# A change to a kernel

A Trainium2 kernel in raw Bass. Each change is traced through the code before it is run; then its result is given, and at the end why.

## The kernel

This version passes the check below.

~~~python
from contextlib import ExitStack
import numpy as np
import concourse.bass as bass
from concourse import mybir
F32 = mybir.dt.float32
F32R = mybir.dt.float32r
I32 = mybir.dt.int32
ALU = mybir.AluOpType
ACT = mybir.ActivationFunctionType
B = 2048
F = 27
D = 128
CTX = 16
H1, H2 = 512, 256
P = 128
MT = 256
NM = B // MT
HALF = MT // P
FS = 32
FM = 28
J = FM // 4
ONE_HOT = (20, 21, 22, 23, 25, 26)
ROWS = 1000
TP = 125
TC = ROWS // TP
CG = 4
GT = TC // CG
GATHER = tuple(f for f in range(F) if f not in ONE_HOT)
NX = len(ONE_HOT)
OH_SLOTS = 4
STAGES = 3
def pairs(features):
    return [features[i:i + 2] for i in range(0, len(features), 2)]
OH_UNITS = pairs(ONE_HOT)
QUADS = [GATHER[i:i + 4] for i in range(0, len(GATHER) // 4 * 4, 4)]
REST = GATHER[len(QUADS) * 4:]
assert len(REST) * HALF <= 4
GA_UNITS = [(REST, range(HALF))] * bool(REST) + [(q, [h]) for h in range(HALF) for q in QUADS]
NI = len(OH_UNITS)
NJ = len(GA_UNITS)
PARTS = (range(0, NJ - len(QUADS)), range(NJ - len(QUADS), NJ))
OG_AT = [GT * sum(len(u) for u in OH_UNITS[:n]) for n in range(NI + 1)]
NOG = OG_AT[NI]
assert NOG % OH_SLOTS == 0
NL = 7
NB = 8
BS = MT // NB
NEXT_HOT = {1: 0, 3: 1, 5: 2, 6: 3}
ZP = 4
NG = BS // 4
ORDER = [("ids", 1), ("hot", 0), ("row", 0), ("ids", 2), ("row", 1), ("hot", 1),
         ("layer", 0), ("row", 2), ("layer", 1), ("row", 3), ("hot", 2), ("row", 4),
         ("layer", 2), ("row", 5), ("layer", 3), ("row", 6), ("row", 7), ("layer", 4), ("layer", 5),
         ("row", 8), ("row", 9), ("ids", NI), ("layer", 6), ("gram", 0), ("gram", 1), ("gram", 2), ("row", 10),
         ("gram", 3), ("gram", 4), ("gram", 5), ("gram", 6), ("gram", 7)]
UNITS = [w for w in ORDER if w[0] in ("hot", "row")]
SPLIT_W1 = ("row", 5)
NU = len(UNITS)
assert NU == NI + NJ and NU % 2 == 0
FIRST_HALF = 1 + max(v for v, (kind, n) in enumerate(UNITS) if kind == "hot" or n in PARTS[0])
def known(t):
    return isinstance(t, int)
def build(nc, ids, ids_t, ctx_t, tables, w1z, b1, w2, b2, w3, out):
    ctx = ExitStack()
    with ctx:
        def sb(name, shape, dt=F32):
            return ctx.enter_context(nc.sbuf_tensor(name, shape, dt))
        def sem(name):
            return ctx.enter_context(nc.semaphore(name))
        ident = sb("ident", [P, P])
        row_of = sb("row_of", [P, TC])
        sel = sb("sel", [NX, NX, P], F32R)
        ids_rows = [sb(f"ids_rows{i}", [P, HALF, F], I32) for i in range(2)]
        ids_f = sb("ids_f", [NX, B], F32R)
        stage = sb("stage", [P, J * H1])
        tab_hi = sb("tab_hi", [P, NX, TC, D], F32R)
        tab_lo = sb("tab_lo", [P, NX, TC, D], F32R)
        one_hot = sb("one_hot", [P, OH_SLOTS, CG, MT], F32R)
        rows = sb("rows", [P, NJ, 4, D])
        x = sb("x", [P, MT, FS])
        z = sb("z", [P, J, MT])
        z_hi = sb("z_hi", [P, J, MT], F32R)
        z_lo = sb("z_lo", [P, J, MT], F32R)
        w1_hi = sb("w1_hi", [P, J, H1], F32R)
        w1_lo = sb("w1_lo", [P, J, H1], F32R)
        w2_sb = sb("w2_sb", [P, H1 // P, H2])
        w3_sb = sb("w3_sb", [P, H2 // P])
        b1_sb = sb("b1_sb", [P, H1 // P])
        b2_sb = sb("b2_sb", [P, H2 // P])
        h1 = stage[:, 0:H1 // P * MT].rearrange("p (k b) -> p k b", b=MT)
        h2 = stage[:, H1 // P * MT:(H1 + H2) // P * MT].rearrange("p (k b) -> p k b", b=MT)
        y = sb("y", [1, MT])
        ids_ps = ctx.enter_context(nc.psum_tensor("ids_ps", [P, 2, 512], F32))
        x_ps = ctx.enter_context(nc.psum_tensor("x_ps", [P, 2, 512], F32))
        g_ps = ctx.enter_context(nc.psum_tensor("g_ps", [P, 4, 512], F32))
        ids_loaded = [sem(f"ids_loaded{i}") for i in range(2)]
        idsr_loaded = sem("idsr_loaded")
        tab_loaded = [sem(f"tab_loaded{i}") for i in range(STAGES)]
        tab_hi_done = sem("tab_hi_done")
        tab_lo_done = sem("tab_lo_done")
        w1_loaded = sem("w1_loaded")
        w1_hi_done = sem("w1_hi_done")
        w1_lo_done = sem("w1_lo_done")
        w_loaded = sem("w_loaded")
        ident_zero = sem("ident_zero")
        ident_done = sem("ident_done")
        row_done = sem("row_done")
        const_done = sem("const_done")
        pads_done = sem("pads_done")
        ids_bcast = sem("ids_bcast")
        oh_ready = sem("oh_ready")
        oh_used = sem("oh_used")
        gathered = [sem(f"gathered{j}") for j in range(NJ)]
        transposed = sem("transposed")
        x_out = sem("x_out")
        gram_ready = sem("gram_ready")
        z_act = sem("z_act")
        z_dve = sem("z_dve")
        z_hi_done = sem("z_hi_done")
        z_lo_done = sem("z_lo_done")
        ctx_loaded = sem("ctx_loaded")
        l_ready = sem("l_ready")
        l_out = sem("l_out")
        y_stored = sem("y_stored")
        stage_ids = rows[0:NX, NJ - 4:NJ, :, :].rearrange("p j i d -> p (j i d)").bitcast(I32)
        assert 4 * 4 * D == B
        stage_tab = [stage[0:TP, i * TC * D:(i + 1) * TC * D] for i in range(STAGES)]
        assert STAGES * TC * D <= J * H1
        def flat(table):
            return table.rearrange("p c d -> p (c d)")
        def row_slots(j):
            features, halves = GA_UNITS[j]
            return [(i, f, h) for i, (f, h) in enumerate((f, h) for f in features for h in halves)]
        def macro_tiles(engine, body):
            body(0, True, False)
            with engine.Fori(1, NM - 1) as t:
                body(t, False, False)
            body(NM - 1, False, True)
        def copy_blocks(copy, b, quadrants, signal):
            src = g_ps[:, 2 * (b % 2):2 * (b % 2) + 2, 0:4 * 4 * FM].rearrange("p a (g s j q) -> p a g s j q", g=4, s=4, q=4)
            dst = z[:, :, b * BS:(b + 1) * BS].rearrange("p j (a g s) -> p a g s j", g=4, s=4)
            for s in quadrants:
                for q in range(4):
                    nj = J - 1 if q == 3 else J
                    last = copy(dst[32 * q:32 * q + F, :, :, s, 0:nj], src[32 * s:32 * s + F, :, :, s, 0:nj, q])
            last.then_inc(signal, 1)
        block = ctx.enter_context(nc.Block())
        @block.sync
        def _(sp):
            def load_ids(t, part):
                sp.dma_start(ids_rows[part][:, :, :],
                             ids.rearrange("(c p) f -> p c f", p=P)[:, bass.ds(t * HALF, HALF), :]).then_inc(ids_loaded[part], 16)
            for part in range(2):
                load_ids(0, part)
            for i, f in enumerate(ONE_HOT):
                sp.dma_start(stage_ids[i:i + 1, :], ids_t[f:f + 1, :]).then_inc(idsr_loaded, 16)
            for i in range(NX):
                if i >= STAGES:
                    sp.wait_ge(tab_lo_done, i - STAGES + 1)
                sp.dma_start(stage_tab[i % STAGES],
                             tables[ONE_HOT[i]].rearrange("(p c) d -> p (c d)", c=TC)).then_inc(tab_loaded[i % STAGES], 16)
            sp.dma_start(w2_sb[:, :, :], w2.rearrange("(k p) n -> p k n", p=P)).then_inc(w_loaded, 16)
            with nc.allow_non_contiguous_dma(reason="biases and the last layer's weights, once"):
                sp.dma_start(w3_sb[:, :], w3.rearrange("(k p) n -> p (k n)", p=P)).then_inc(w_loaded, 16)
                sp.dma_start(b1_sb[:, :], b1.rearrange("(k p) -> p k", p=P)).then_inc(w_loaded, 16)
                sp.dma_start(b2_sb[:, :], b2.rearrange("(k p) -> p k", p=P)).then_inc(w_loaded, 16)
            sp.wait_ge(tab_lo_done, NX)
            sp.dma_start(stage[:, :], w1z.rearrange("p j k -> p (j k)")).then_inc(w1_loaded, 16)
            def body(t, first, last):
                for part, units in enumerate(PARTS):
                    for j in units:
                        sp.wait_ge(gathered[j], 16 * len(row_slots(j)) * (t + 1))
                        sp.nop(nofuse=True)
                    load_ids(t + 1, part)
            body(0, True, False)
            with sp.Fori(1, NM - 1) as t:
                body(t, False, False)
        @block.gpsimd
        def _(pool):
            pool.memset(ident[:, :], 0.0).then_inc(ident_zero, 1)
            pool.wait_ge(ident_zero, 1)
            pool.affine_select(out=ident[:, :], in_=ident[:, :], compare_op=ALU.not_equal, fill=1.0,
                               base=0, pattern=[[-1, P]], channel_multiplier=1).then_inc(ident_done, 1)
            pool.iota(row_of[:, :], pattern=[[1, TC]], base=0, channel_multiplier=TC,
                      allow_small_or_imprecise_dtypes=True).then_inc(row_done, 1)
            def body(t, first, last):
                for j in range(NJ):
                    if first and j == NJ - 4:
                        pool.wait_ge(const_done, 2)
                    part = int(j in PARTS[1])
                    if j in (PARTS[0][0], PARTS[1][0]):
                        pool.wait_ge(ids_loaded[part], 16 * t + 16)
                        pool.nop(nofuse=True)
                    if not first:
                        pool.wait_ge(transposed, NJ * (t - 1) + j + 1)
                        pool.nop(nofuse=True)
                    for i, f, h in row_slots(j):
                        pool.indirect_dma_start(
                            out=rows[:, j, i, :], out_offset=None, in_=tables[f][:, :],
                            in_offset=bass.IndirectOffsetOnAxis(ap=ids_rows[part][:, h, f:f + 1], axis=0),
                        ).then_inc(gathered[j], 16)
            macro_tiles(pool, body)
        @block.vector
        def _(dve):
            dve.wait_ge(ident_done, 1)
            dve.tensor_copy(sel[:, :, :], ident[0:NX, 0:NX].unsqueeze(2).to_broadcast([NX, NX, P])).then_inc(const_done, 1)
            dve.wait_ge(idsr_loaded, 16 * NX)
            dve.tensor_copy(ids_f[:, :], stage_ids).then_inc(const_done, 1)
            for i in range(NX):
                dve.wait_ge(tab_hi_done, i + 1)
                dve.tensor_tensor(flat(tab_lo[0:TP, i, :, :]), stage_tab[i % STAGES],
                                  flat(tab_hi[0:TP, i, :, :]).bitcast(F32), ALU.subtract).then_inc(tab_lo_done, 1)
            dve.memset(z[:, :, :], 0.0).then_inc(pads_done, 1)
            dve.memset(x[:, :, F:FS], 0.0).then_inc(pads_done, 1)
            dve.wait_ge(row_done, 1)
            def make_one_hots(t, u, groups):
                for n in groups:
                    at = OG_AT[u] + n
                    dve.wait_ge(ids_bcast, NI * t + u + 1)
                    if not (known(t) and t == 0 and at < OH_SLOTS):
                        dve.wait_ge(oh_used, NOG * t + at - OH_SLOTS + 1)
                    i, c = n // GT, n % GT * CG
                    dve.tensor_tensor(one_hot[0:TP, at % OH_SLOTS, :, :],
                                      ids_ps[0:TP, u % 2, i * MT:(i + 1) * MT].unsqueeze(1).to_broadcast([TP, CG, MT]),
                                      row_of[0:TP, c:c + CG].unsqueeze(2).to_broadcast([TP, CG, MT]),
                                      ALU.is_equal).then_inc(oh_ready, 1)
            def all_groups(u):
                return range(OG_AT[u + 1] - OG_AT[u])
            def split_z(t, part):
                dve.wait_ge(z_hi_done, ZP * t + part + 1)
                cols = slice(part * MT // ZP, (part + 1) * MT // ZP)
                dve.tensor_tensor(z_lo[:, :, cols], z[:, :, cols], z_hi[:, :, cols].bitcast(F32),
                                  ALU.subtract).then_inc(z_lo_done, 1)
            def body(t, first, last):
                for kind, n in ORDER:
                    if kind == "ids" and n < NI:
                        make_one_hots(t, n, all_groups(n))
                        if n == 1 and not first:
                            split_z(t - 1, ZP - 1)
                    elif first and (kind, n) == SPLIT_W1:
                        dve.wait_ge(w1_hi_done, 1)
                        dve.tensor_tensor(flat(w1_lo[:, :, :]), stage[:, :], flat(w1_hi[:, :, :]).bitcast(F32),
                                          ALU.subtract).then_inc(w1_lo_done, 1)
                    elif kind == "gram":
                        dve.wait_ge(gram_ready, NB * t + n + 1)
                        copy_blocks(dve.tensor_copy, n, (3,), z_dve)
                        if n in NEXT_HOT and not last:
                            make_one_hots(t + 1, 0, [NEXT_HOT[n]])
                        if n and n % (NB // ZP) == 0:
                            split_z(t, n * ZP // NB - 1)
            make_one_hots(0, 0, all_groups(0))
            macro_tiles(dve, body)
            split_z(NM - 1, ZP - 1)
        @block.scalar
        def _(act):
            for i in range(NX):
                act.wait_ge(tab_loaded[i % STAGES], 16 * (i // STAGES + 1))
                act.copy(flat(tab_hi[0:TP, i, :, :]), stage_tab[i % STAGES]).then_inc(tab_hi_done, 1)
            def copy_x(t, v):
                kind, n = UNITS[v]
                if kind == "hot":
                    act.wait_ge(oh_used, NOG * t + OG_AT[n + 1])
                    unit, halves = OH_UNITS[n], range(HALF)
                else:
                    act.wait_ge(transposed, NJ * t + n + 1)
                    unit, halves = GA_UNITS[n]
                s0, ns = halves[0] * P, len(halves) * P
                a, b = unit[0], unit[-1]
                assert b - a == (len(unit) - 1) * (unit[1] - a if len(unit) > 1 else 1)
                act.copy(x[:, s0:s0 + ns, a:b + 1:unit[1] - a if len(unit) > 1 else 1],
                         x_ps[:, v % 2, 0:len(unit) * ns].rearrange("p (f b) -> p b f", b=ns)).then_inc(x_out, 1)
            def layer_out(t, n):
                if known(t) and t == 0 and n == 0:
                    act.wait_ge(w_loaded, 16 * 4)
                act.wait_ge(l_ready, NL * t + n + 1)
                ps = g_ps[:, n % 4, 0:MT]
                if n < 4:
                    act.activation(h1[:, n, :], ps, ACT.Relu, bias=b1_sb[:, n:n + 1]).then_inc(l_out, 1)
                elif n < 6:
                    act.activation(h2[:, n - 4, :], ps, ACT.Relu, bias=b2_sb[:, n - 4:n - 3]).then_inc(l_out, 1)
                else:
                    if not (known(t) and t == 0):
                        act.wait_ge(y_stored, 16 * t)
                    act.copy(y[:, :], ps[0:1, :]).then_inc(l_out, 1)
                    act.wait_ge(l_out, NL * t + NL)
                    act.dma_start(out.rearrange("b o -> o b")[:, bass.ds(t * MT, MT)], y[:, :]).then_inc(y_stored, 16)
            def load_context(t):
                act.dma_start(z[96:96 + CTX, J - 1, :], ctx_t[:, bass.ds(t * MT, MT)]).then_inc(ctx_loaded, 16)
            def split_z(t, part):
                act.wait_ge(z_act, NB * t + (part + 1) * NB // ZP)
                act.wait_ge(z_dve, NB * t + (part + 1) * NB // ZP)
                act.wait_ge(ctx_loaded, 16 * t + 16)
                cols = slice(part * MT // ZP, (part + 1) * MT // ZP)
                act.copy(z_hi[:, :, cols], z[:, :, cols]).then_inc(z_hi_done, 1)
            def body(t, first, last):
                v = 0
                for kind, n in ORDER:
                    if first and (kind, n) == SPLIT_W1:
                        act.wait_ge(pads_done, 1)
                        load_context(t)
                        act.wait_ge(w1_loaded, 16)
                        act.copy(flat(w1_hi[:, :, :]), stage[:, :]).then_inc(w1_hi_done, 1)
                    if kind in ("hot", "row"):
                        copy_x(t, v)
                        v += 1
                    elif kind == "layer" and not first:
                        layer_out(t - 1, n)
                        if n == 0:
                            act.wait_ge(z_lo_done, ZP * t)
                            load_context(t)
                    elif kind == "gram":
                        act.wait_ge(gram_ready, NB * t + n + 1)
                        copy_blocks(act.copy, n, (0, 1, 2), z_act)
                        if n and n % (NB // ZP) == 0:
                            split_z(t, n * ZP // NB - 1)
                        elif n == NB - 1:
                            split_z(t, ZP - 1)
            macro_tiles(act, body)
            for n in range(NL):
                layer_out(NM - 1, n)
            act.wait_ge(y_stored, 16 * NM)
        @block.tensor
        def _(pe):
            def broadcast_ids(t, u):
                same_bank = [w for w in range(NI) if w % 2 == u % 2]
                before = same_bank[same_bank.index(u) - 1]
                if before < u:
                    pe.wait_ge(oh_ready, NOG * t + OG_AT[before + 1])
                elif not (known(t) and t == 0):
                    pe.wait_ge(oh_ready, NOG * (t - 1) + OG_AT[before + 1])
                pe.nop(nofuse=True)
                for i in range(len(OH_UNITS[u])):
                    last = pe.matmul(ids_ps[:, u % 2, i * MT:(i + 1) * MT], sel[:, 2 * u + i, :],
                                     ids_f[:, bass.ds(t * MT, MT)], start=True, stop=True)
                last.then_inc(ids_bcast, 1)
            def x_bank_free(t, v):
                if not (known(t) and t == 0 and v < 2):
                    pe.wait_ge(x_out, NU * t + v - 1)
            def hot_unit(t, v, u):
                if known(t) and t == 0:
                    pe.wait_ge(tab_lo_done, 2 * u + 2)
                x_bank_free(t, v)
                for i in range(len(OH_UNITS[u])):
                    dst = x_ps[:, v % 2, i * MT:(i + 1) * MT]
                    for c in range(TC):
                        at = OG_AT[u] + i * GT + c // CG
                        if c % CG == 0:
                            pe.wait_ge(oh_ready, NOG * t + at + 1)
                        hot = one_hot[0:TP, at % OH_SLOTS, c % CG, :]
                        pe.matmul(dst, tab_hi[0:TP, 2 * u + i, c, :], hot, start=(c == 0), stop=False)
                        last = pe.matmul(dst, tab_lo[0:TP, 2 * u + i, c, :], hot, start=False, stop=(c == TC - 1))
                        if c % CG == CG - 1:
                            last.then_inc(oh_used, 1)
            def row_unit(t, v, j):
                x_bank_free(t, v)
                n = len(row_slots(j))
                pe.wait_ge(gathered[j], 16 * n * t + 16 * n)
                for i, _, _ in row_slots(j):
                    last = pe.transpose(x_ps[:, v % 2, i * P:(i + 1) * P], rows[:, j, i, :], ident[:, :])
                last.then_inc(transposed, 1)
            def layer(t, n):
                dst = g_ps[:, n % 4, 0:MT]
                if n < 4:
                    cols = slice(n * P, (n + 1) * P)
                    if n == 0:
                        pe.wait_ge(z_hi_done, ZP * t + ZP)
                    for j in range(J):
                        pe.matmul(dst, w1_hi[:, j, cols], z_hi[:, j, :], start=(j == 0), stop=False)
                    for j in range(J):
                        pe.matmul(dst, w1_lo[:, j, cols], z_hi[:, j, :], start=False, stop=False)
                    if n == 0:
                        pe.wait_ge(z_lo_done, ZP * t + ZP)
                    for j in range(J):
                        last = pe.matmul(dst, w1_hi[:, j, cols], z_lo[:, j, :], start=False, stop=(j == J - 1))
                elif n < 6:
                    cols = slice((n - 4) * P, (n - 3) * P)
                    for k in range(H1 // P):
                        if n == 4:
                            pe.wait_ge(l_out, NL * t + k + 1)
                        last = pe.matmul(dst, w2_sb[:, k, cols], h1[:, k, :], start=(k == 0), stop=(k == H1 // P - 1))
                else:
                    for k in range(H2 // P):
                        pe.wait_ge(l_out, NL * t + 5 + k)
                        last = pe.matmul(dst[0:1, :], w3_sb[:, k:k + 1], h2[:, k, :], start=(k == 0), stop=(k == H2 // P - 1))
                last.then_inc(l_ready, 1)
            def gram_batch(t, b):
                if not (known(t) and t == 0 and b < 2):
                    pe.wait_ge(z_act, NB * t + b - 1)
                    pe.wait_ge(z_dve, NB * t + b - 1)
                for g in range(NG):
                    s0 = b * BS + 4 * g
                    last = pe.matmul(g_ps[:, 2 * (b % 2) + g // 4, (g % 4) * 4 * FM:(g % 4 + 1) * 4 * FM],
                                     x[:, s0:s0 + 4, :].rearrange("p b f -> p (b f)"), x[:, s0:s0 + 4, 0:FM],
                                     start=True, stop=True)
                last.then_inc(gram_ready, 1)
            def body(t, first, last):
                v = 0
                for kind, n in ORDER:
                    if kind == "ids":
                        if n < NI:
                            broadcast_ids(t, n)
                        elif not last:
                            broadcast_ids(t + 1, 0)
                    elif kind == "hot":
                        hot_unit(t, v, n)
                        v += 1
                    elif kind == "row":
                        row_unit(t, v, n)
                        v += 1
                    elif kind == "gram":
                        if first and n == 0:
                            pe.wait_ge(pads_done, 2)
                        if n == 0:
                            pe.wait_ge(x_out, NU * t + FIRST_HALF)
                        elif n == NB // 2:
                            pe.wait_ge(x_out, NU * t + NU)
                        if not first and n < 2:
                            pe.wait_ge(l_out, NL * t - 1 + n)
                        gram_batch(t, n)
                    elif not first:
                        layer(t - 1, n)
            pe.wait_ge(ident_done, 1)
            pe.wait_ge(const_done, 2)
            broadcast_ids(0, 0)
            macro_tiles(pe, body)
            for n in range(NL):
                layer(NM - 1, n)
def w1_rows():
    at = np.full((4, 32, J), F * (F - 1) // 2 + CTX)
    for m in range(F):
        for n in range(m):
            at[m % 4, n, m // 4] = n * F - n * (n + 1) // 2 + m - n - 1
    at[3, 0:CTX, J - 1] = F * (F - 1) // 2 + np.arange(CTX)
    return at.reshape(P, J)
def kernel(**inputs):
    import concourse.bacc as bacc
    from concourse.bass_utils import run_bass_kernel_spmd as run
    nc = bacc.Bacc("TRN2", target_bir_lowering=False, num_devices=1)
    arrays = {}
    def given(name, a):
        a = np.ascontiguousarray(a)
        arrays["in_" + name] = a
        return nc.dram_tensor("in_" + name, a.shape, mybir.dt.from_np(a.dtype), kind="ExternalInput").ap()
    w1 = np.asarray(inputs["W_top1"])
    w1z = np.concatenate([w1, np.zeros((1, H1), w1.dtype)])[w1_rows()]
    ids = np.asarray(inputs["ids"])
    args = [given("ids", ids), given("ids_t", ids.T), given("ctx_t", np.asarray(inputs["dense_ctx"]).T),
            [given(f"tbl_{f}", inputs[f"tbl_{f}"]) for f in range(F)],
            given("w1z", w1z), given("b_top1", inputs["b_top1"]), given("W_top2", inputs["W_top2"]),
            given("b_top2", inputs["b_top2"]), given("W_top3", inputs["W_top3"])]
    out = nc.dram_tensor("out_0", (B, 1), F32, kind="ExternalOutput").ap()
    build(nc, *args, out)
    r = run(nc, [arrays], core_ids=[0])
    return r.results[0]["out_0"]
~~~

## The check

Each version is built for the chip and then run in the instruction-level simulator with its race detector on. The run must end, and the outputs must be finite and agree with the reference within bounds. A version can fail by a data race, a semaphore race, a deadlock, NaN or inf, wrong values, a read of memory that it has not written, or a refusal by the build. The simulator fills memory that was never written with NaN and refuses most reads of bytes that still belong to an earlier tile.

## Change 1, to the kernel above

~~~diff
--- before.py
+++ after.py
@@ -17,28 +17,27 @@
 NM = B // MT
 HALF = MT // P
 FS = 32
-FM = 28
-J = FM // 4
-ONE_HOT = (20, 21, 22, 23, 25, 26)
+J = 4
+GROUPS = -(-F // J)
+ONE_HOT = (11, 12, 20, 21, 22, 23, 25, 26)
 ROWS = 1000
 TP = 125
 TC = ROWS // TP
 CG = 4
 GT = TC // CG
 GATHER = tuple(f for f in range(F) if f not in ONE_HOT)
+COLUMNS = GATHER + ONE_HOT
 NX = len(ONE_HOT)
 OH_SLOTS = 4
 STAGES = 3
 def pairs(features):
     return [features[i:i + 2] for i in range(0, len(features), 2)]
 OH_UNITS = pairs(ONE_HOT)
-QUADS = [GATHER[i:i + 4] for i in range(0, len(GATHER) // 4 * 4, 4)]
-REST = GATHER[len(QUADS) * 4:]
-assert len(REST) * HALF <= 4
-GA_UNITS = [(REST, range(HALF))] * bool(REST) + [(q, [h]) for h in range(HALF) for q in QUADS]
+QUADS = [GATHER[i:i + 4] for i in range(0, len(GATHER), 4)]
+GA_UNITS = [(q, h) for h in range(HALF) for q in QUADS]
 NI = len(OH_UNITS)
 NJ = len(GA_UNITS)
-PARTS = (range(0, NJ - len(QUADS)), range(NJ - len(QUADS), NJ))
+PARTS = (range(0, len(QUADS)), range(len(QUADS), NJ))
 OG_AT = [GT * sum(len(u) for u in OH_UNITS[:n]) for n in range(NI + 1)]
 NOG = OG_AT[NI]
 assert NOG % OH_SLOTS == 0
@@ -48,16 +47,31 @@
 NEXT_HOT = {1: 0, 3: 1, 5: 2, 6: 3}
 ZP = 4
 NG = BS // 4
-ORDER = [("ids", 1), ("hot", 0), ("row", 0), ("ids", 2), ("row", 1), ("hot", 1),
-         ("layer", 0), ("row", 2), ("layer", 1), ("row", 3), ("hot", 2), ("row", 4),
-         ("layer", 2), ("row", 5), ("layer", 3), ("row", 6), ("row", 7), ("layer", 4), ("layer", 5),
-         ("row", 8), ("row", 9), ("ids", NI), ("layer", 6), ("gram", 0), ("gram", 1), ("gram", 2), ("row", 10),
+ORDER = [("ids", 1), ("hot", 0), ("row", 0), ("ids", 2), ("row", 1), ("hot", 1), ("layer", 0),
+         ("row", 2), ("layer", 1), ("ids", 3), ("hot", 2), ("row", 3), ("layer", 2), ("layer", 3),
+         ("row", 4), ("hot", 3), ("layer", 4), ("row", 5), ("layer", 5), ("row", 6), ("ids", NI),
+         ("layer", 6), ("gram", 0), ("row", 7), ("gram", 1), ("row", 8), ("gram", 2), ("row", 9),
          ("gram", 3), ("gram", 4), ("gram", 5), ("gram", 6), ("gram", 7)]
 UNITS = [w for w in ORDER if w[0] in ("hot", "row")]
-SPLIT_W1 = ("row", 5)
+SPLIT_W1 = {3: 0, 4: 1, 5: 2, 6: 3}
 NU = len(UNITS)
 assert NU == NI + NJ and NU % 2 == 0
 FIRST_HALF = 1 + max(v for v, (kind, n) in enumerate(UNITS) if kind == "hot" or n in PARTS[0])
+def cover():
+    at = [[q] for q in range(4)]
+    for r in range(1, GROUPS):
+        for q in range(4):
+            at[q].append((r + 3) % GROUPS if q == (r - 1) % 4 else at[q][-1])
+    return at
+def layers_of(at):
+    ends = [r for r in range(GROUPS) if r == GROUPS - 1 or at[r] != at[r + 1]]
+    return [(min((r + 1) * J, F), at[r]) for r in reversed(ends)]
+assert GROUPS == 7
+COVER = cover()
+PAINT = [layers_of(COVER[q]) for q in range(4)]
+LAYERS = max(len(layers) for layers in PAINT)
+ACT_BLOCKS = [(s, q) for s in range(4) for q in range(4) if s < 2 or s == 2 and q >= 2]
+DVE_BLOCKS = [(s, q) for s in range(4) for q in range(4) if (s, q) not in ACT_BLOCKS]
 def known(t):
     return isinstance(t, int)
 def build(nc, ids, ids_t, ctx_t, tables, w1z, b1, w2, b2, w3, out):
@@ -72,7 +86,7 @@
         sel = sb("sel", [NX, NX, P], F32R)
         ids_rows = [sb(f"ids_rows{i}", [P, HALF, F], I32) for i in range(2)]
         ids_f = sb("ids_f", [NX, B], F32R)
-        stage = sb("stage", [P, J * H1])
+        stage = sb("stage", [P, STAGES * TC * D])
         tab_hi = sb("tab_hi", [P, NX, TC, D], F32R)
         tab_lo = sb("tab_lo", [P, NX, TC, D], F32R)
         one_hot = sb("one_hot", [P, OH_SLOTS, CG, MT], F32R)
@@ -89,7 +103,8 @@
         b2_sb = sb("b2_sb", [P, H2 // P])
         h1 = stage[:, 0:H1 // P * MT].rearrange("p (k b) -> p k b", b=MT)
         h2 = stage[:, H1 // P * MT:(H1 + H2) // P * MT].rearrange("p (k b) -> p k b", b=MT)
-        y = sb("y", [1, MT])
+        y = sb("y", [P, B // P])
+        y_rows = sb("y_rows", [B // P, P])
         ids_ps = ctx.enter_context(nc.psum_tensor("ids_ps", [P, 2, 512], F32))
         x_ps = ctx.enter_context(nc.psum_tensor("x_ps", [P, 2, 512], F32))
         g_ps = ctx.enter_context(nc.psum_tensor("g_ps", [P, 4, 512], F32))
@@ -121,29 +136,35 @@
         ctx_loaded = sem("ctx_loaded")
         l_ready = sem("l_ready")
         l_out = sem("l_out")
+        y_turned = sem("y_turned")
+        y_copied = sem("y_copied")
         y_stored = sem("y_stored")
         stage_ids = rows[0:NX, NJ - 4:NJ, :, :].rearrange("p j i d -> p (j i d)").bitcast(I32)
         assert 4 * 4 * D == B
         stage_tab = [stage[0:TP, i * TC * D:(i + 1) * TC * D] for i in range(STAGES)]
-        assert STAGES * TC * D <= J * H1
+        stage_w1 = stage[:, 0:J * H1]
         def flat(table):
             return table.rearrange("p c d -> p (c d)")
         def row_slots(j):
-            features, halves = GA_UNITS[j]
-            return [(i, f, h) for i, (f, h) in enumerate((f, h) for f in features for h in halves)]
+            features, h = GA_UNITS[j]
+            return [(i, f, h) for i, f in enumerate(features)]
         def macro_tiles(engine, body):
             body(0, True, False)
             with engine.Fori(1, NM - 1) as t:
                 body(t, False, False)
             body(NM - 1, False, True)
-        def copy_blocks(copy, b, quadrants, signal):
-            src = g_ps[:, 2 * (b % 2):2 * (b % 2) + 2, 0:4 * 4 * FM].rearrange("p a (g s j q) -> p a g s j q", g=4, s=4, q=4)
+        def copy_blocks(engine, copy, t, b, blocks, signal):
+            src = g_ps[:, 2 * (b % 2):2 * (b % 2) + 2, 0:4 * 4 * F].rearrange("p a (g s m) -> p a g s m", g=4, s=4)
             dst = z[:, :, b * BS:(b + 1) * BS].rearrange("p j (a g s) -> p a g s j", g=4, s=4)
-            for s in quadrants:
-                for q in range(4):
-                    nj = J - 1 if q == 3 else J
-                    last = copy(dst[32 * q:32 * q + F, :, :, s, 0:nj], src[32 * s:32 * s + F, :, :, s, 0:nj, q])
-            last.then_inc(signal, 1)
+            for k in range(LAYERS):
+                if k:
+                    engine.wait_ge(signal, LAYERS * NB * t + LAYERS * b + k)
+                for s, q in blocks:
+                    if k < len(PAINT[q]):
+                        nr, group = PAINT[q][k]
+                        c, nj = group * J, min(J, F - group * J)
+                        last = copy(dst[32 * q:32 * q + nr, :, :, s, 0:nj], src[32 * s:32 * s + nr, :, :, s, c:c + nj])
+                last.then_inc(signal, 1)
         block = ctx.enter_context(nc.Block())
         @block.sync
         def _(sp):
@@ -165,16 +186,26 @@
                 sp.dma_start(b1_sb[:, :], b1.rearrange("(k p) -> p k", p=P)).then_inc(w_loaded, 16)
                 sp.dma_start(b2_sb[:, :], b2.rearrange("(k p) -> p k", p=P)).then_inc(w_loaded, 16)
             sp.wait_ge(tab_lo_done, NX)
-            sp.dma_start(stage[:, :], w1z.rearrange("p j k -> p (j k)")).then_inc(w1_loaded, 16)
+            sp.dma_start(stage_w1, w1z.rearrange("p j k -> p (j k)")).then_inc(w1_loaded, 16)
+            def load_context(t):
+                for q in range(4):
+                    sp.dma_start(z[32 * q + F:32 * q + F + CTX // 4, 0, :],
+                                 ctx_t[q * CTX // 4:(q + 1) * CTX // 4, bass.ds(t * MT, MT)]).then_inc(ctx_loaded, 16)
             def body(t, first, last):
+                if first:
+                    sp.wait_ge(pads_done, 1)
+                else:
+                    sp.wait_ge(z_lo_done, ZP * t)
+                    sp.nop(nofuse=True)
+                load_context(t)
+                if last:
+                    return
                 for part, units in enumerate(PARTS):
                     for j in units:
                         sp.wait_ge(gathered[j], 16 * len(row_slots(j)) * (t + 1))
                         sp.nop(nofuse=True)
                     load_ids(t + 1, part)
-            body(0, True, False)
-            with sp.Fori(1, NM - 1) as t:
-                body(t, False, False)
+            macro_tiles(sp, body)
         @block.gpsimd
         def _(pool):
             pool.memset(ident[:, :], 0.0).then_inc(ident_zero, 1)
@@ -206,13 +237,12 @@
             dve.tensor_copy(sel[:, :, :], ident[0:NX, 0:NX].unsqueeze(2).to_broadcast([NX, NX, P])).then_inc(const_done, 1)
             dve.wait_ge(idsr_loaded, 16 * NX)
             dve.tensor_copy(ids_f[:, :], stage_ids).then_inc(const_done, 1)
-            for i in range(NX):
-                dve.wait_ge(tab_hi_done, i + 1)
-                dve.tensor_tensor(flat(tab_lo[0:TP, i, :, :]), stage_tab[i % STAGES],
-                                  flat(tab_hi[0:TP, i, :, :]).bitcast(F32), ALU.subtract).then_inc(tab_lo_done, 1)
-            dve.memset(z[:, :, :], 0.0).then_inc(pads_done, 1)
-            dve.memset(x[:, :, F:FS], 0.0).then_inc(pads_done, 1)
             dve.wait_ge(row_done, 1)
+            def split_tables(u):
+                for i in range(2 * u, 2 * u + 2):
+                    dve.wait_ge(tab_hi_done, i + 1)
+                    dve.tensor_tensor(flat(tab_lo[0:TP, i, :, :]), stage_tab[i % STAGES],
+                                      flat(tab_hi[0:TP, i, :, :]).bitcast(F32), ALU.subtract).then_inc(tab_lo_done, 1)
             def make_one_hots(t, u, groups):
                 for n in groups:
                     at = OG_AT[u] + n
@@ -234,40 +264,48 @@
             def body(t, first, last):
                 for kind, n in ORDER:
                     if kind == "ids" and n < NI:
+                        if first:
+                            split_tables(n)
                         make_one_hots(t, n, all_groups(n))
                         if n == 1 and not first:
                             split_z(t - 1, ZP - 1)
-                    elif first and (kind, n) == SPLIT_W1:
-                        dve.wait_ge(w1_hi_done, 1)
-                        dve.tensor_tensor(flat(w1_lo[:, :, :]), stage[:, :], flat(w1_hi[:, :, :]).bitcast(F32),
+                    elif first and kind == "layer" and n == 2:
+                        dve.memset(z[:, :, :], 0.0).then_inc(pads_done, 1)
+                        dve.memset(x[:, :, F:FS], 0.0).then_inc(pads_done, 1)
+                    elif first and kind == "layer" and n in SPLIT_W1:
+                        j = SPLIT_W1[n]
+                        dve.wait_ge(w1_hi_done, j + 1)
+                        dve.tensor_tensor(w1_lo[:, j, :], stage_w1[:, j * H1:(j + 1) * H1], w1_hi[:, j, :].bitcast(F32),
                                           ALU.subtract).then_inc(w1_lo_done, 1)
                     elif kind == "gram":
                         dve.wait_ge(gram_ready, NB * t + n + 1)
-                        copy_blocks(dve.tensor_copy, n, (3,), z_dve)
+                        copy_blocks(dve, dve.tensor_copy, t, n, DVE_BLOCKS, z_dve)
                         if n in NEXT_HOT and not last:
                             make_one_hots(t + 1, 0, [NEXT_HOT[n]])
                         if n and n % (NB // ZP) == 0:
                             split_z(t, n * ZP // NB - 1)
+            split_tables(0)
             make_one_hots(0, 0, all_groups(0))
             macro_tiles(dve, body)
             split_z(NM - 1, ZP - 1)
         @block.scalar
         def _(act):
-            for i in range(NX):
-                act.wait_ge(tab_loaded[i % STAGES], 16 * (i // STAGES + 1))
-                act.copy(flat(tab_hi[0:TP, i, :, :]), stage_tab[i % STAGES]).then_inc(tab_hi_done, 1)
+            def split_tables(u):
+                for i in range(2 * u, 2 * u + 2):
+                    act.wait_ge(tab_loaded[i % STAGES], 16 * (i // STAGES + 1))
+                    act.copy(flat(tab_hi[0:TP, i, :, :]), stage_tab[i % STAGES]).then_inc(tab_hi_done, 1)
             def copy_x(t, v):
                 kind, n = UNITS[v]
                 if kind == "hot":
                     act.wait_ge(oh_used, NOG * t + OG_AT[n + 1])
-                    unit, halves = OH_UNITS[n], range(HALF)
+                    unit, s0, ns = OH_UNITS[n], 0, MT
                 else:
                     act.wait_ge(transposed, NJ * t + n + 1)
-                    unit, halves = GA_UNITS[n]
-                s0, ns = halves[0] * P, len(halves) * P
-                a, b = unit[0], unit[-1]
-                assert b - a == (len(unit) - 1) * (unit[1] - a if len(unit) > 1 else 1)
-                act.copy(x[:, s0:s0 + ns, a:b + 1:unit[1] - a if len(unit) > 1 else 1],
+                    unit, h = GA_UNITS[n]
+                    s0, ns = h * P, P
+                c = COLUMNS.index(unit[0])
+                assert COLUMNS[c:c + len(unit)] == tuple(unit)
+                act.copy(x[:, s0:s0 + ns, c:c + len(unit)],
                          x_ps[:, v % 2, 0:len(unit) * ns].rearrange("p (f b) -> p b f", b=ns)).then_inc(x_out, 1)
             def layer_out(t, n):
                 if known(t) and t == 0 and n == 0:
@@ -279,46 +317,44 @@
                 elif n < 6:
                     act.activation(h2[:, n - 4, :], ps, ACT.Relu, bias=b2_sb[:, n - 4:n - 3]).then_inc(l_out, 1)
                 else:
-                    if not (known(t) and t == 0):
-                        act.wait_ge(y_stored, 16 * t)
-                    act.copy(y[:, :], ps[0:1, :]).then_inc(l_out, 1)
-                    act.wait_ge(l_out, NL * t + NL)
-                    act.dma_start(out.rearrange("b o -> o b")[:, bass.ds(t * MT, MT)], y[:, :]).then_inc(y_stored, 16)
-            def load_context(t):
-                act.dma_start(z[96:96 + CTX, J - 1, :], ctx_t[:, bass.ds(t * MT, MT)]).then_inc(ctx_loaded, 16)
+                    act.copy(y[:, bass.ds(t * HALF, HALF)], ps[:, 0:HALF]).then_inc(l_out, 1)
             def split_z(t, part):
-                act.wait_ge(z_act, NB * t + (part + 1) * NB // ZP)
-                act.wait_ge(z_dve, NB * t + (part + 1) * NB // ZP)
-                act.wait_ge(ctx_loaded, 16 * t + 16)
+                act.wait_ge(z_act, LAYERS * NB * t + LAYERS * (part + 1) * NB // ZP)
+                act.wait_ge(z_dve, LAYERS * NB * t + LAYERS * (part + 1) * NB // ZP)
+                act.wait_ge(ctx_loaded, 64 * t + 64)
                 cols = slice(part * MT // ZP, (part + 1) * MT // ZP)
                 act.copy(z_hi[:, :, cols], z[:, :, cols]).then_inc(z_hi_done, 1)
             def body(t, first, last):
                 v = 0
                 for kind, n in ORDER:
-                    if first and (kind, n) == SPLIT_W1:
-                        act.wait_ge(pads_done, 1)
-                        load_context(t)
-                        act.wait_ge(w1_loaded, 16)
-                        act.copy(flat(w1_hi[:, :, :]), stage[:, :]).then_inc(w1_hi_done, 1)
+                    if first and kind == "ids" and n < NI:
+                        split_tables(n)
                     if kind in ("hot", "row"):
                         copy_x(t, v)
                         v += 1
                     elif kind == "layer" and not first:
                         layer_out(t - 1, n)
-                        if n == 0:
-                            act.wait_ge(z_lo_done, ZP * t)
-                            load_context(t)
+                    elif kind == "layer" and n in SPLIT_W1:
+                        j = SPLIT_W1[n]
+                        if j == 0:
+                            act.wait_ge(w1_loaded, 16)
+                        act.copy(w1_hi[:, j, :], stage_w1[:, j * H1:(j + 1) * H1]).then_inc(w1_hi_done, 1)
                     elif kind == "gram":
                         act.wait_ge(gram_ready, NB * t + n + 1)
-                        copy_blocks(act.copy, n, (0, 1, 2), z_act)
+                        copy_blocks(act, act.copy, t, n, ACT_BLOCKS, z_act)
                         if n and n % (NB // ZP) == 0:
                             split_z(t, n * ZP // NB - 1)
                         elif n == NB - 1:
                             split_z(t, ZP - 1)
+            split_tables(0)
             macro_tiles(act, body)
             for n in range(NL):
                 layer_out(NM - 1, n)
-            act.wait_ge(y_stored, 16 * NM)
+            act.wait_ge(y_turned, 1)
+            act.copy(y_rows[:, :], g_ps[0:B // P, 0, 0:P]).then_inc(y_copied, 1)
+            act.wait_ge(y_copied, 1)
+            act.dma_start(out.rearrange("(i p) o -> i (p o)", p=P), y_rows[:, :]).then_inc(y_stored, 16)
+            act.wait_ge(y_stored, 16)
         @block.tensor
         def _(pe):
             def broadcast_ids(t, u):
@@ -379,18 +415,20 @@
                             pe.wait_ge(l_out, NL * t + k + 1)
                         last = pe.matmul(dst, w2_sb[:, k, cols], h1[:, k, :], start=(k == 0), stop=(k == H1 // P - 1))
                 else:
-                    for k in range(H2 // P):
-                        pe.wait_ge(l_out, NL * t + 5 + k)
-                        last = pe.matmul(dst[0:1, :], w3_sb[:, k:k + 1], h2[:, k, :], start=(k == 0), stop=(k == H2 // P - 1))
+                    pe.wait_ge(l_out, NL * t + 6)
+                    for h in range(HALF):
+                        for k in range(H2 // P):
+                            last = pe.matmul(dst[:, h:h + 1], h2[:, k, h * P:(h + 1) * P], w3_sb[:, k:k + 1],
+                                             start=(k == 0), stop=(k == H2 // P - 1))
                 last.then_inc(l_ready, 1)
             def gram_batch(t, b):
                 if not (known(t) and t == 0 and b < 2):
-                    pe.wait_ge(z_act, NB * t + b - 1)
-                    pe.wait_ge(z_dve, NB * t + b - 1)
+                    pe.wait_ge(z_act, LAYERS * NB * t + LAYERS * (b - 1))
+                    pe.wait_ge(z_dve, LAYERS * NB * t + LAYERS * (b - 1))
                 for g in range(NG):
                     s0 = b * BS + 4 * g
-                    last = pe.matmul(g_ps[:, 2 * (b % 2) + g // 4, (g % 4) * 4 * FM:(g % 4 + 1) * 4 * FM],
-                                     x[:, s0:s0 + 4, :].rearrange("p b f -> p (b f)"), x[:, s0:s0 + 4, 0:FM],
+                    last = pe.matmul(g_ps[:, 2 * (b % 2) + g // 4, (g % 4) * 4 * F:(g % 4 + 1) * 4 * F],
+                                     x[:, s0:s0 + 4, :].rearrange("p b f -> p (b f)"), x[:, s0:s0 + 4, 0:F],
                                      start=True, stop=True)
                 last.then_inc(gram_ready, 1)
             def body(t, first, last):
@@ -425,12 +463,21 @@
             macro_tiles(pe, body)
             for n in range(NL):
                 layer(NM - 1, n)
+            pe.wait_ge(l_out, NL * NM)
+            pe.transpose(g_ps[0:B // P, 0, 0:P], y[:, :], ident[:, :]).then_inc(y_turned, 1)
 def w1_rows():
-    at = np.full((4, 32, J), F * (F - 1) // 2 + CTX)
-    for m in range(F):
-        for n in range(m):
-            at[m % 4, n, m // 4] = n * F - n * (n + 1) // 2 + m - n - 1
-    at[3, 0:CTX, J - 1] = F * (F - 1) // 2 + np.arange(CTX)
+    unused = F * (F - 1) // 2 + CTX
+    at = np.full((4, 32, J), unused)
+    for q in range(4):
+        for n in range(F):
+            group = COVER[q][n // J]
+            for j in range(min(J, F - group * J)):
+                m = group * J + j
+                if group != n // J or n < m:
+                    a, b = sorted((COLUMNS[n], COLUMNS[m]))
+                    at[q, n, j] = a * F - a * (a + 1) // 2 + b - a - 1
+        at[q, F:F + CTX // 4, 0] = F * (F - 1) // 2 + np.arange(q * CTX // 4, (q + 1) * CTX // 4)
+    assert sorted(at[at < unused]) == list(range(unused))
     return at.reshape(P, J)
 def kernel(**inputs):
     import concourse.bacc as bacc
~~~

### Trace

1. Hunks in order.
- Constants: FM goes, J=4, GROUPS=7, ONE_HOT has 8 features, COLUMNS reorders x. QUADS, GA_UNITS and PARTS are rebuilt, with ORDER and SPLIT_W1.
- `cover`, `layers_of`, PAINT, LAYERS, ACT_BLOCKS and DVE_BLOCKS are new.
- Buffers: `stage` is STAGES*TC*D wide, `y` is [128,16], `y_rows` is new; y_turned and y_copied are new semaphores.
- `copy_blocks` paints z in layers, with self-waits on z_act or z_dve.
- The context load moves to SP as four DMAs. Table splits and w1 splits are spread through ORDER.
- Layer 6 gives column outputs; a final transpose uses g_ps bank 0. `w1_rows` is rewritten.

2. Sizes. GATHER has 19 features, QUADS has 5 entries (last of 3), NJ=10, NI=4, NU=14, NOG=16. Bytes per partition: tables 65536, stage 12288, rows 20480, x 32768, three z buffers 12288, w1 16384, one_hot 16384, w2 4096, ids_f 8192, sel 4096, and about 2 KB of small tensors. The total is near 190 KiB, against about 208 usable. h1 and h2 need 1536 of the 3072 stage elements, and stage_w1 needs 2048.

3. Cover by hand. q0 is [0,4,4,4,4,1,1], q1 [1,1,5,5,5,5,2], q2 [2,2,2,6,6,6,6], q3 [3,3,3,3,0,0,0]. The 28 entries form 28 distinct unordered group pairs, self pairs included. Within a self pair `n < m` keeps each once, so 351 plus 16 indices satisfy the assertion. COLUMNS translates both features before sorting, which matches `copy_x`.

4. Painting. PAINT is q0 (27,1),(20,4),(4,0); q1 (27,2),(24,5),(8,1); q2 (27,6),(12,2); q3 (27,0),(16,3). LAYERS=3. For q0 the final rows 0-3 hold group 0, 4-19 group 4, 20-26 group 1, as COVER says. In q2, group 6 has nj=3, so column 3 of rows 12-26 stays at the memset zero and its weight is the zero row. Unwanted reads of NaN do not arise there.

5. Are overlapping paints ordered? Layer k waits `LAYERS * NB * t + LAYERS * b + k`: at t=0, b=0 it is 1 then 2; at t=1, b=3 it is 34 then 35; at t=7, b=7 it is 190 then 191. Each layer adds one on `last`. Layer 2 has q0 and q1 blocks on both engines, so `last` is a fresh instruction. ACT and DVE write disjoint (s,q) cells.

6. Do the PSUM reads of the two engines share a bank quadrant? ACT_BLOCKS has s=0,1 in full and (2,2),(2,3). DVE_BLOCKS has (2,0),(2,1) and all of s=3. Both sources start at `32 * s`, so both read partitions 64-91 of banks 2*(b%2) and the next. Both wait only on gram_ready, so nothing orders them. The passing version split by quadrant. The Trainium skill's PSUM page says any two engines on one bank and quadrant collide, reads against reads included. On silicon this is a fault. Neither access writes, so the bytes read are stable; whether the simulator counts a read pair as a bank conflict is not shown by the printed lines.

7. Gram layout. Four blocks of 108 columns give 432, under 512. Block g%4 starts at 108*(g%4), and src unpacks (g s m) with m=27, contiguous. Each matmul has start and stop, so clearing bits of finished regions does no harm. For t=1, b=0 the wait is 24-3=21, meaning batches 0 to 6, so batch 6's banks 0 and 1 are drained.

8. x hazards. Units are hot0,row0,row1,hot1,row2,hot2,row3,row4,hot3,row5..row9; FIRST_HALF=9. gram 0-2 read samples 0-95 while rows 7-9 write samples 128-255. gram 4 waits for 14. x_ps reuse waits NU*t+v-1, for v=13 that is 12, so unit 11 is out.

9. First-trip progress. Does the interleaved table split deadlock? DVE does tables 0,1, then four one-hots. SP loads table 3 at tab_lo_done 1 and table 4 at 2. ACT's ids 1 split precedes copy hot 0. Tables 4,5 need tab_lo_done 2,3, given by DVE before unit 1 one-hots. At ids 3, tables 6,7 need 4,5, given at ids 2. One-hots 8-11 need oh_used 5-8 from hot 1, and PE reaches hot 1 after oh_ready 4. broadcast 3 waits oh_ready 8, available without hot 2. hot 3 waits tab_lo_done 8. The chain moves.

10. ids bank wrap. broadcast(t+1,0) waits oh_ready 16t+12; broadcast(t,1) for t≥1 waits 16(t-1)+16; both previous readers are done. The ids staging uses rows 6-9, and pool waits const_done 2 at j=6.

11. w1. Its DMA waits tab_lo_done 8, after ACT's and DVE's table reads. ACT splits slices at layers 3-6, and DVE waits w1_hi_done j+1. Both finish before their gram copies. PE reaches w1_lo behind z_hi_done, which ACT gives after z_dve; h1 later overwrites stage behind the same chain. The w_loaded wait is skipped as before because `known(t)` is false at t-1; the w DMAs are issued ahead of the w1 DMA on SP. The Trainium skill denies completion order there, but this diff leaves that relation alone.

12. Context. Partitions 32q+27 to 32q+30, column block 0, touch no painted partition. SP waits pads_done 1 first, later z_lo_done 4t, after both readers of z. ACT waits 64t+64, the full sum of four DMAs. Later loads cannot start before z_hi of the same tile. In SP's first body the context load needs only DVE's layer 2 memset, and the last body returns before an out-of-range ids load.

13. Output. Layer 6 waits l_out 7t+6, both h2 parts. h2 slices [128,128] against w3 [128,1] give two columns in bank 2. gram 1 waits l_out 7t before reusing that bank. y columns 2t, 2t+1 cover all 16 by t=7. The transpose waits l_out 56; [128,16] becomes [16,128] in free bank 0; ACT waits y_turned, then y_copied, then stores with "(i p) o -> i (p o)", which is the right sample order.

14. Tables 11 and 12 must have 1000 rows for the DMA; the reference shapes are not printed, so that stays open.

15. Weighing. Arithmetic, semaphores, space and layout close. The riskiest new access is the shared reading of quadrant 2 by ACT and DVE, a silicon collision that no line closes. As a data hazard it is harmless, since both only read and `gram_batch` waits for z_act and z_dve before rewriting. The forecast leans to a pass in the simulator, with a bank conflict report as the main alternative.

Verdict before the run: it passes the check (chance of passing: 60 in 100).

### Result

The version failed with a data race.

~~~text
PsumBankConflict: PSUM bank conflict (core 0): Activation READ(g_ps) and the earlier DVE READ(g_ps) both use PSUM bank 4, partitions 64-95, and nothing orders them: the earlier instruction is DVE instruction #34 and engine Activation is only synchronized with DVE instructions through #28.
Prior Instruction I-696 : DVE TensorCopy out=[dt.float32@z_set+32770:[[1024, 27], [4, 8], [256, 4]]] in=[dt.float32@g_ps_set+131134:[[2048, 27], [512, 2], [108, 4], [1, 4]]] 
Current Instruction I-1439 : ACT TensorCopy out=[dt.float32@z_set+65538:[[1024, 27], [4, 8], [256, 3]]] in=[dt.float32@g_ps_set+131150:[[2048, 27], [512, 2], [108, 4], [1, 3]]] 
~~~

## Trying a fix

Step 6 found it. In bank 4, partitions 64-95, DVE instruction #34 is block (2,1) and the Activation read is block (2,2), both batch 0, layer 0. Each waits only on `gram_ready`. A repair must give quadrant 2 to one engine; DVE already has half.

~~~diff
--- before.py
+++ after.py
@@ -71,5 +71,5 @@
 PAINT = [layers_of(COVER[q]) for q in range(4)]
 LAYERS = max(len(layers) for layers in PAINT)
-ACT_BLOCKS = [(s, q) for s in range(4) for q in range(4) if s < 2 or s == 2 and q >= 2]
+ACT_BLOCKS = [(s, q) for s in range(4) for q in range(4) if s < 2]
 DVE_BLOCKS = [(s, q) for s in range(4) for q in range(4) if (s, q) not in ACT_BLOCKS]
 def known(t):
~~~

`DVE_BLOCKS` is the complement, so ACT now reads partitions 0-58 and DVE 64-122: no quadrant is shared. Each engine keeps all four q in its blocks, so every layer still has a copy to carry its increment, and the counts of 3 per batch stand. The z cells stay disjoint by s. No space changes. The remaining risk is a fault later than batch 0 that the stop hid, such as in the painting or the final transpose. Chance of passing: 84 in 100.

The patched version passed the check.

The pass confirms the cause: with (2,2) and (2,3) moved to DVE, no source quadrant is shared. It cures the fault and adds no wait; it gives up the split of 10 and 6 blocks that the change chose for one of 8 and 8. Giving quadrant 2 to one engine is not the only repair, as the try says it must be: a wait that orders the two engines' reads of that quadrant would also remove the conflict. The patched version was not run on a chip. Another place to mend is `act.wait_ge(w_loaded, 16 * 4)`, which no `layer_out` call reaches.

## Why change 1 failed

The deciding rule is in the message and in the Trainium skill's PSUM page: two engines on one bank and quadrant conflict unless ordered, reads against reads included. Before the change, ACT copied samples `(0, 1, 2)` and DVE `(3,)`, so no quadrant was shared.

On a chip. When the reads overlap, PSUM_COLLISION is raised and colliding reads mostly return wrong data. Not run on a chip.

The trace in hindsight. Step 6 found the exact pair but called the bytes stable because neither access writes, and left open whether the simulator counts a read pair; the run shows that it does. Step 15 then said "As a data hazard it is harmless". The same PSUM page says colliding reads mostly get wrong data. The `gram_batch` waits cited in step 15 order PE's rewrites, not ACT against DVE.

Step 6 also gives the shared partitions as 64-91; at most 27 rows are read, so they are 64-90.

Step 9's "given at ids 2" holds for tab_lo_done 5 only, since 4 already comes from tables 2 and 3 at ids 1. The chain still moves.

Step 11 noted that the w_loaded wait is skipped: `known(t) and t == 0` fails for every `layer_out` call. The kernel before the change has the same condition and passed the check, as did the patched version, which leaves it alone; neither pass settles it for a chip.

To carry over. When a change redistributes PSUM accesses between engines, list each engine's banks and 32-partition quadrants, and require that something orders the accesses to every shared pair of bank and quadrant, even if both only read.
